# A change to a kernel

A Trainium2 kernel in Tile for eight cores. Each change is traced through the code before it is run; then its result is given, and at the end why.

## The inputs

From the reference program:

~~~python
kernel_name = 'mk_decoder_preln_d1_seqx_r4_97a3f2'
~~~

The reference program's inputs, by name, type and shape, before any split over the cores:

~~~text
x: bfloat16 [32, 112, 256]
ctx_1024: bfloat16 [32, 375, 256]
L0_attn_wq: bfloat16 [256, 8, 128]
L0_attn_wk: bfloat16 [256, 8, 128]
L0_attn_wv: bfloat16 [256, 8, 128]
L0_attn_wo: bfloat16 [8, 128, 256]
L0_ffn_w1: bfloat16 [1024, 256]
L0_ffn_b1: bfloat16 [1024]
L0_ffn_w2: bfloat16 [256, 1024]
L0_ffn_b2: bfloat16 [256]
~~~

## The kernel

This version passes the check below.

~~~python
import ml_dtypes
import numpy as np
import concourse.bass as bass
from concourse import mybir
BF = mybir.dt.bfloat16
F16 = mybir.dt.float16
F32 = mybir.dt.float32
I32 = mybir.dt.int32
ACT = mybir.ActivationFunctionType
ALU = mybir.AluOpType
AX = mybir.AxisListType
PSUM = bass.MemoryType.PSUM
NB, T, M, H, D, F = 4, 112, 256, 8, 128, 1024
SCHEDULE = (
    "7k 26a 27a 25a 29a 28a 30a 51b 52a 3k 0c 1a 31b 168c 97a 32a 239a 98a 240a 2b 1k 100a 169c 3a 101a 241a 33a "
    "242a 34a 102a 99a 265b 105a 122a 123c 170c 171a 193b 35a 4a 5c 103a 194a 106a 37a 172a 264b 243a 112a 7c 104a "
    "38a 41a 173b 6c 113a 108a 174a 36c 42a 43a 39a 114a 44a 109a 138a 115a 47a 185a 116a 45c 118a 183a 117a 176a "
    "175a 119c 121c 40a 177a 110a 67a 184a 46b 48c 180a 377a 186a 50c 107b 378b 344a 188a 49a 178a 311a 244a 111b "
    "53a 14a 245a 54b 11a 312b 55b 187b 247a 182b 246a 56b 120b 8a 254a 57b 190a 248a 58b 9b 65a 124a 345b 59b 125b "
    "60b 126b 192a 249c 61b 10a 256a 255a 127b 62b 17a 68a 128b 63a 129b 191b 130b 257a 64a 209a 66a 15b 195a 410a "
    "253c 258b 259b 18b 262c 196b 16a 261c 411b 197b 69a 131b 198b 132b 199b 133b 139a 200b 201b 202b 19a 12b 134a "
    "203b 250a 263c 204a 179b 70a 207a 20a 210a 205a 266a 71a 208a 135a 278a 267b 74a 136a 13a 189b 268b 181a 140a "
    "75a 269b 72a 137a 206a 76a 23a 270b 251b 73a 280a 143a 77a 24b 271b 80a 141a 211a 144a 81a 78a 142a 272b 260a "
    "145a 79a 82a 273b 6k 212a 146a 252b 274b 214a 83a 147a 213a 21a 281b 216a 215a 148a 84a 279b 275c 217a 86a 1k "
    "22a 151a 85a 276a 87a 1k 218a 277a 88a 152a 90a 149a 89b 282a 219a 150a 153a 91a 220a 222a 221b 154a 92a 283a "
    "157a 223a 94b 93b 284b 224a 228a 155a 287a 158a 95b 156a 285a 225a 159a 1k 96b 288a 161a 226a 286a 313b 3k "
    "227a 289a 162a 314b 290a 229a 163a 315b 160b 232a 316a 293a 230a 233a 165b 317d 294a 164b 318d 234a 291a 295a "
    "231b 166b 292a 296a 235b 319a 236b 310a 297a 167b 237b 298a 320a 346b 299a 321a 238b 303a 347b 300a 1k 348b "
    "322a 379b 349a 301a 304b 323a 380b 302a 381b 350a 351a 305a 382a 324a 352a 306a 307b 353a 383c 325a 340b 354a "
    "384c 326a 308b 327a 355a 329a 328a 385a 356a 309b 386b 330b 412a 387a 331c 357a 1k 388a 413a 332a 358b 373b "
    "389a 414a 333a 415a 359b 334a 390a 360b 416b 362b 391b 361a 417b 335b 336a 406b 418a 392b 363a 337a 341a 338b "
    "395a 393b 419a 364a 394a 420a 339b 365a 396b 421a 342a 366a 397c 422a 343a 398a 423a 368d 443a 399a 439b 367a "
    "424b 371d 445a 425b 400d 426b 428a 369a 427a 444a 401c 402d 372d 370a 374a 429b 404c 430c 375a 403d 447a 405c "
    "431a 376a 407a 446a 432a 448a 408a 433a 409a 449a 453a 434a 435a 450a 436a 440a 437a 454a 438a 441a 455a 451a "
    "442a 458a 452a 457a 460a 459a 456a 462a 461a "
)
SLOTS = (
    "01023145200341510602112230345364212516405327141123240011401153020403150041012240753641304225524161145206371642"
    "003006215130150213230420131534601103543220163520103424351263150014023514026130511450322412531061303024352"
)
def input_shard_spec():
    every = ("core_a", "core_b", "hbm")
    return {
        "x": (every, None, None),
        "ctx_1024": (every, None, None),
        "L0_ffn_w1": (every, None),
        "L0_ffn_w2": (None, every),
    }
def _pack(parts):
    where, at = {}, 0
    for k, v in parts.items():
        where[k] = (at, v.shape[1])
        at += v.shape[1]
    return np.concatenate(list(parts.values()), axis=1).astype(ml_dtypes.bfloat16), where
def _consts():
    pos = np.arange(T, dtype=np.float64)
    fr = 2500.0 ** (-np.arange(64, dtype=np.float64) / 64)
    rad = (pos[None, :] * fr[:, None]).astype(np.float32)
    cos = np.tile(np.cos(rad), (2, 1))
    sin = np.tile(np.sin(rad), (2, 1))
    i = np.arange(128)
    blk = np.zeros((128, 2), np.float32)
    blk[:64, 0] = 1
    blk[64:, 1] = 1
    tri, put = np.zeros((128, 56), np.float32), np.zeros((128, 2, T), np.float32)
    for r in (0, 64):
        tri[r:r + 56] = np.where(i[None, :56] > i[:56, None], np.float32(-1e30), np.float32(0))
        tri[r + 56] = -1e30
        for k in range(56):
            put[r + k, 0, k] = put[r + k, 1, 56 + k] = 1
        put[r + 56, 1, 0:56] = 1
    first = {"eye": np.eye(128, dtype=np.float32), "blk": blk}
    one = {
        "cos": cos,
        "sin": np.concatenate([sin, -sin], axis=1),
        "tri": tri,
        "put": put.reshape(128, -1),
    }
    bs = np.zeros((128, 4, T), np.float32)
    for c in range(4):
        bs[c, c] = 1
    bs[32] = 1
    two = {"bsel": bs.reshape(128, -1), "ones": np.ones((128, 128), np.float32)}
    return _pack(first), _pack(one), _pack(two)
class Op:
    def __init__(self, engs, fn, r, w, b):
        self.engs, self.fn, self.r, self.w, self.b = engs, fn, list(r), list(w), b
        self.deps, self.users = set(), set()
        self.eng = self.lead = None
class Buf:
    def __init__(self, make, res=None):
        self.make, self.res, self.tile, self.ops, self.held, self.slot = make, res, None, 0, False, 0
    def __call__(self):
        if self.tile is None:
            self.tile = self.make(self.slot) if self.res else self.make()
        return self.tile
class Plan:
    def __init__(self, limits):
        self.ops, self.last_w, self.readers, self.limits, self.at = [], {}, {}, dict(limits), {}
    def ready(self, key, t):
        self.at[key] = t
    def add(self, b, engs, fn, r=(), w=(), lead=None):
        o = Op(engs, fn, r, w, b)
        o.lead = lead
        for k in o.r + o.w:
            if k in self.last_w:
                o.deps.add(self.last_w[k])
        for k in o.w:
            o.deps.update(self.readers.get(k, ()))
        o.deps.discard(o)
        for k in o.r:
            self.readers.setdefault(k, []).append(o)
        for k in o.w:
            self.last_w[k] = o
            self.readers[k] = []
        o.bufs = list(dict.fromkeys(k[0] if isinstance(k, tuple) else k for k in o.r + o.w))
        o.bufs = [k for k in o.bufs if isinstance(k, Buf) and k.res]
        for k in o.bufs:
            k.ops += 1
        for d in o.deps:
            d.users.add(o)
        o.t0 = max([self.at.get(k, 0.0) for k in o.r] + [0.0])
        self.ops.append(o)
        return o
def dve(n, rate=1.0, ptr=0):
    return 65 + n / (0.96 * rate) + 61 * ptr
def act(n, psum=True, ptr=0):
    return (51 if psum else 93) + n / 1.2 + 93 * ptr
def pl2(n):
    return 60 + 1.98 * n
def pl1(n):
    return 1.04 * n
def pe(k, n):
    return k * max(30.0, n * 0.513)
def kernel(tc, ins, outs):
    nc = tc.nc
    out = outs[0]
    (tab0, where0), (tab1, where1), (tab2, where2) = _consts()
    ctab0 = nc.inline_tensor(tab0)
    ctab1 = nc.inline_tensor(tab1)
    ctab2 = nc.inline_tensor(tab2)
    mm = nc.tensor.matmul
    limits = {"p": 7, "eo": 4, "sq": 3, "AB": 8, "QK": 3, "rx": 2, "P": 6, "PT": 4, "OT": 4, "V": 8, "row": 6, "g4": 2,
              "hq": 4}
    with (
        tc.tile_pool(name="cst", bufs=1) as cst,
        tc.tile_pool(name="wk", bufs=1) as wk,
        tc.tile_pool(name="ps", bufs=1, space=PSUM) as ps,
    ):
        plan = Plan(limits)
        add = plan.add
        def const(shape, dt, name):
            return cst.tile(shape, dt, name=name)
        def bank(shape, dt=F32):
            return Buf(lambda i: ps.tile(shape, dt, tag="p%d" % i, name="p"), "p")
        def bank2(shape, dt=F32):
            return Buf(lambda i: ps.tile(shape, dt, tag="pp%d" % i, name="pp"), "pp")
        def buf(tag, shape, dt=BF):
            return Buf(lambda i: wk.tile(shape, dt, tag="%s%d" % (tag, i), name=tag), tag)
        def own(name, shape, dt=F32):
            return Buf(lambda: cst.tile(shape, dt, name=name))
        def copy(e, dst, src):
            {"dve": nc.vector.tensor_copy, "act": nc.scalar.copy, "pool": nc.gpsimd.tensor_copy}[e](dst, src)
        def V(e):
            return nc.vector if e == "dve" else nc.gpsimd
        x = const([T, NB, M], BF, "x")
        nc.sync.dma_start(out=x[:, 0], in_=ins["x"][0])
        ct0, ct1 = const([128, tab0.shape[1]], BF, "ct0"), const([128, tab1.shape[1]], BF, "ct1")
        nc.scalar.dma_start(out=ct0[:], in_=ctab0[:, :])
        raw, wf = {}, const([128, 512], BF, "wf")
        for k in ("wk", "wq", "wv"):
            raw[k] = const([128, 2, H, D], BF, "raw_" + k)
        cx, wo = const([125, NB, 3, M], BF, "cx"), const([128, H, M], BF, "wo")
        raw["b1"], raw["b2"] = const([4, 2, 128], BF, "raw_b1"), const([1, M], BF, "raw_b2")
        ct2 = const([128, tab2.shape[1]], BF, "ct2")
        for k, dst, src in (
            ("wk", raw["wk"][:, :, 0:4], ins["L0_attn_wk"].rearrange("(c p) h d -> p c h d", c=2)[:, :, 0:4]),
            ("x", x[:, 1:NB], ins["x"][1:NB].rearrange("b t m -> t b m")),
            ("wk", raw["wk"][:, :, 4:8], ins["L0_attn_wk"].rearrange("(c p) h d -> p c h d", c=2)[:, :, 4:8]),
            ("t1", ct1[:], ctab1[:, :]),
            ("wq", raw["wq"][:, :, 0:4], ins["L0_attn_wq"].rearrange("(c p) h d -> p c h d", c=2)[:, :, 0:4]),
            ("wq", raw["wq"][:, :, 4:8], ins["L0_attn_wq"].rearrange("(c p) h d -> p c h d", c=2)[:, :, 4:8]),
            ("wf", wf[:, 0:256], ins["L0_ffn_w1"][:, :]),
            ("wf", wf[:, 256:512].rearrange("p (c f) -> p c f", c=2), ins["L0_ffn_w2"].rearrange("(c p) f -> p c f", p=128)),
            ("wv", raw["wv"][:], ins["L0_attn_wv"].rearrange("(c p) h d -> p c h d", c=2)),
            ("t2", ct2[:], ctab2[:, :]),
            ("cx", cx[:], ins["ctx_1024"].rearrange("b (c p) m -> p b c m", p=125)),
            ("wo", wo[:], ins["L0_attn_wo"].rearrange("h d m -> d h m")),
            ("b1", raw["b1"][:], ins["L0_ffn_b1"].rearrange("(g c p) -> c g p", g=2, c=4)),
            ("b2", raw["b2"][:], ins["L0_ffn_b2"].rearrange("(o m) -> o m", o=1)),
        ):
            nc.sync.dma_start(out=dst, in_=src)
        for k, t in (("x0", 2370), ("t0", 2920), ("wk0", 3660), ("x", 4180), ("wk1", 4970), ("t1", 5430), ("wq0", 6230), ("wq1", 7020), ("wf", 7600),
                     ("wv", 9000), ("t2", 9500), ("cx", 11900), ("wo", 13500), ("b1", 13600), ("b2", 13700)):
            plan.ready(k, t)
        wv = raw["wv"][:].rearrange("p c h d -> p c (h d)")
        def C(name, rows=128):
            t, w_ = (ct0, where0) if name in where0 else (ct1, where1) if name in where1 else (ct2, where2)
            a, w = w_[name]
            return t[0:rows, a:a + w]
        eye = C("eye")
        eyeT = eye[0:T, 0:T]
        cosb = C("cos").unsqueeze(1).broadcast_to([128, 8, T])
        sinb = C("sin").rearrange("p (e t) -> p e t", e=2).unsqueeze(1).broadcast_to([128, 4, 2, T])
        tri, put = C("tri").unsqueeze(1).broadcast_to([128, 4, 56]), C("put").rearrange("p (k t) -> p k t", k=2)
        blk, bsel, ones = C("blk"), C("bsel"), C("ones")
        nhalf = const([128, 1], F32, "nhalf")
        nc.vector.memset(nhalf[:], -0.5)
        n128 = const([128, T], BF, "n128")
        nc.vector.memset(n128[:], -128.0)
        zero = const([128, 256], BF, "zero")
        nc.gpsimd.memset(zero[:], 0.0)
        spare = ps.tile([128, 256], F32, tag="spare", name="spare")
        def idle(n):
            for _ in range(n):
                mm(spare[:], zero[:, 0:128], zero[:], start=True, stop=True)
        b1r = const([128, 2, 128], BF, "b1r")
        nc.vector.memset(b1r[:], 0.0)
        nc.vector.memset(b1r[32:33], 128.0)
        perm = {}
        for k in ("wk", "wq"):
            perm[k] = const([128, 2, 2, H, 64], BF, k + "p")
            for u in range(2):
                for e_ in range(2):
                    def f(e, k=k, e_=e_, u=u):
                        copy(e, perm[k][:, :, e_, u * 4:u * 4 + 4], raw[k][:, :, u * 4:u * 4 + 4, e_ * 64:(e_ + 1) * 64])
                    add(0, {"dve": 198, "act": act(512, False), "pool": pl1(512)}, f, [k + str(u)], [(k + "p", u, e_)])
        wmine = const([128, 512], BF, "wmine")
        wall = const([128, 8, 512], BF, "wall")
        def quant(dst, dkey, src, skey, n, shape, back):
            big = False
            a = buf("big", shape) if big else own("qa" + skey, shape, BF)
            f = buf("big", shape, F16) if big else own("qf" + skey, shape, F16)
            add(1, {"dve": dve(n, 4)}, lambda e: nc.vector.tensor_scalar(a()[:], src, -2.0, 127.0 / 64, ALU.max, ALU.min),
                [skey], [a])
            for s, d, dk, v1, v2 in ((a, f, f, 64.0, 1536.0), (f, dst, dkey, -1536.0, back)):
                o0, o1 = (ALU.mult, ALU.add) if d is f else (ALU.add, ALU.mult)
                def g(e, s=s, d=d, v1=v1, v2=v2, o0=o0, o1=o1):
                    V(e).tensor_scalar(d()[:] if isinstance(d, Buf) else d, s()[:], v1, v2, o0, o1)
                add(1, {"dve": dve(n, 4), "pool": 150 + 0.85 * n}, g, [s], [dk])
        wq_ = own("wfq", [128, 512], BF)
        quant(wq_, wq_, wf[:], "wf", 512, [128, 512], 1.0 / 64)
        quant(b1r[0:4], "b1r", raw["b1"][:], "b1", 256, [4, 2, 128], 0.25)
        b2q = own("b2q", [1, M], BF)
        quant(b2q, b2q, raw["b2"][:], "b2", 256, [1, M], 0.25)
        pw = bank([128, 4, 128], BF)
        def f(e):
            for k in range(4):
                nc.tensor.transpose(pw()[:, k, :], wq_()[:, k * 128:(k + 1) * 128], eye)
        add(0, {"pe": pe(4, 128)}, f, [wq_, "t0"], [pw])
        add(0, {"dve": 331, "act": 478}, lambda e: copy(e, wmine[:], pw()[:].rearrange("p k f -> p (k f)")), [pw], ["wmine"])
        net = {}
        def f(e):
            net["w"] = net["cc"].remote_dma_broadcast_einops(wall[:], wmine[:], remote_sem=net["cc"].sems[2 * NB],
                                                             repeat="R p f -> S p R f")
        add(0, {"pool": 60}, f, ["wmine"], ["wsent"])
        add(0, {"net": 2950}, lambda e: net["cc"].wait_inc(net["cc"].sems[2 * NB], net["w"], acquire=[wall[:]]),
            ["wsent"], ["wall"])
        pc, corr = bank([T, M]), own("corr", [T, M])
        def f(e):
            for c in range(8):
                mm(pc()[:], n128[:], wall[:, c, 256:512], start=(c == 0), stop=False)
            mm(pc()[:], ones[0:1, 0:T], b2q()[:], start=False, stop=True)
        add(1, {"pe": pe(9, 256)}, f, ["wall", b2q, "t2"], [pc])
        def f(e):
            if e == "act":
                nc.scalar.activation(corr()[:], pc()[:], ACT.Copy, scale=1.0 / 16)
            else:
                nc.vector.tensor_scalar(corr()[:], pc()[:], 1.0 / 16, None, ALU.mult)
        add(1, {"dve": 331, "act": 264}, f, [pc], [corr])
        pb, b1c = bank([128, 2, 4]), own("b1c", [128, 2, 4])
        def f(e):
            for g_ in range(2):
                mm(pb()[:, g_, :], b1r[:, g_, :], bsel.rearrange("p (c t) -> p c t", c=4)[:, :, 0], start=True, stop=True)
        add(1, {"pe": pe(2, 112)}, f, ["b1r", "t2"], [pb])
        add(1, {"dve": 75, "act": 70}, lambda e: copy(e, b1c()[:], pb()[:]), [pb], [b1c])
        mine = [const([T, M], BF, "mine%d" % b) for b in range(NB)]
        every = {(b, hf): const([(64, 48)[hf], 8, M], BF, "every%d%d" % (b, hf)) for b in range(NB) for hf in range(2)}
        eye16 = const([T, T], F16, "eye16")
        low16, one16 = const([T, 128], F16, "low16"), const([T, 2, T], F16, "one16")
        nc.gpsimd.memset(low16[:], 0.0)
        nc.gpsimd.memset(low16[0:1], -1536.0)
        nc.gpsimd.memset(one16[:], 1.0)
        add(1, {"dve": 95, "pool": 220}, lambda e: V(e).tensor_scalar(eye16[:], eyeT, 16.0, 0.0, ALU.mult, ALU.add), ["t0"], ["eye16"])
        def transposed(b, dst, src):
            p = bank([128, 2, T], BF)
            def f(e):
                for c in range(2):
                    nc.tensor.transpose(p()[:, c, :], src()[:, c * 128:(c + 1) * 128], eyeT)
            add(b, {"pe": pe(2, T)}, f, [src, "t0"], [p])
            add(b, {"dve": 181, "act": 238}, lambda e: copy(e, dst()[:], p()[:]), [p], [dst])
        def stats(b, tag, xin, xkey):
            st, mv, ve = own("st%s%d" % (tag, b), [T, 6]), own("mv%s%d" % (tag, b), [T, 2]), own("ve%s%d" % (tag, b), [T, 1])
            junk = buf("row", [T, M])
            def f(e):
                if e == "act":
                    nc.scalar.activation(junk()[:], xin(), ACT.Copy, accum_out=st()[:, 0:1])
                    nc.scalar.activation(junk()[:], xin(), ACT.Square, accum_out=st()[:, 1:2])
                else:
                    nc.vector.bn_stats(st()[:], xin())
            lead = add(b, {"dve": 335, "dve2": 335, "act": 2 * (act(256, False) + 93)}, f, [xkey], [st, junk])
            def f(e):
                if e != "pool":
                    nc.vector.bn_aggr(mv()[:], st()[:])
                    return
                mean, a = mv()[:, 0:1], st()
                nc.gpsimd.tensor_scalar(mean, a[:, 0:1], 1.0 / M, 0.0, ALU.mult, ALU.add)
                nc.gpsimd.tensor_tensor(a[:, 2:3], mean, a[:, 0:1], ALU.mult)
                nc.gpsimd.tensor_tensor(a[:, 3:4], a[:, 1:2], a[:, 2:3], ALU.subtract)
                nc.gpsimd.tensor_scalar(ve()[:], a[:, 3:4], 1.0 / M, 1e-5, ALU.mult, ALU.add)
            add(b, {"dve": 75, "dve2": 75, "pool": 900}, f, [st], [mv, ve], lead=lead)
            def f(e):
                if e != "sp":
                    V(e).tensor_scalar(ve()[:], mv()[:, 1:2], 1.0, 1e-5, ALU.mult, ALU.add)
            add(b, {"dve": 69, "pool": 151, "sp": 0}, f, [mv], [ve], lead=lead)
            return mv, ve
        def rsqrt(b, tag, ve):
            rs = own("rs%s%d" % (tag, b), [T, 1])
            add(b, {"pool": 505}, lambda e: nc.gpsimd.tensor_tensor(rs()[:], ve()[:], nhalf[0:T], ALU.pow), [ve], [rs])
            return rs
        def batch(b):
            xk = "x" if b else "x0"
            mv, ve = stats(b, "a", lambda: x[:, b, :], xk)
            xc = buf("row", [T, M])
            add(b, {"dve": 196}, lambda e: nc.vector.tensor_scalar(xc()[:], x[:, b, :], mv()[:, 0:1], None, ALU.subtract),
                [xk, mv], [xc])
            xT = own("xT%d" % b, [128, 2, T], BF)
            transposed(b, xT, xc)
            rot, sqs, leads = {}, {}, {}
            for nm in ("wk", "wq"):
                eo, sq = buf("eo", [128, 4, 2, T]), buf("sq", [128, 4, 2, T])
                A, B = buf("AB", [128, 4, 2, T]), buf("AB", [128, 4, 2, T])
                lead = None
                for u in range(2):
                    p = bank([128, 2, 2, T])
                    def f(e, p=p, u=u, nm=nm):
                        for pp in range(2):
                            pr = u * 2 + pp
                            for e_ in range(2):
                                for c in range(2):
                                    mm(p()[:, pp, e_, :],
                                       perm[nm][:, c, e_, 2 * pr:2 * pr + 2, :].rearrange("p h d -> p (h d)"),
                                       xT()[:, c, :], start=(c == 0), stop=(c == 1))
                    add(b, {"pe": pe(8, T)}, f, [xT, (nm + "p", u, 0), (nm + "p", u, 1)], [p])
                    o = add(b, {"act": act(448), "dve": dve(448)}, lambda e, p=p, eo=eo, u=u: copy(e, eo()[:, 2 * u:2 * u + 2], p()[:]),
                            [p], [(eo, u)], lead=lead)
                    lead = lead or o
                ek = [(eo, 0), (eo, 1)]
                def f(e, eo=eo, sq=sq):
                    if e == "act":
                        nc.scalar.square(sq()[:], eo()[:])
                    else:
                        V(e).tensor_tensor(sq()[:], eo()[:], eo()[:], ALU.mult)
                add(b, {"act": act(896, False), "dve": 535, "pool": 1831}, f, ek, [sq])
                two = {"dve": 535, "pool": 1831}
                add(b, two, lambda e, A=A, eo=eo: V(e).tensor_tensor(
                    A()[:].rearrange("p a e t -> p (a e) t"), eo()[:].rearrange("p a e t -> p (a e) t"), cosb, ALU.mult),
                    ek + ["t1"], [A])
                add(b, two, lambda e, B=B, eo=eo: V(e).tensor_tensor(B()[:], eo()[:], sinb, ALU.mult), ek + ["t1"], [B])
                if nm == "wk":
                    add(b, two, lambda e, A=A, B=B: V(e).tensor_tensor(A()[:], A()[:], B()[:, :, ::-1, :], ALU.add), [B], [A])
                rot[nm], sqs[nm] = (A, B), sq
                def f(e, sq=sq):
                    if e != "sp":
                        V(e).tensor_tensor(sq()[:, :, 0], sq()[:, :, 0], sq()[:, :, 1], ALU.add)
                leads[nm] = add(b, {"dve": 298, "pool": 947, "sp": 0}, f, [], [sq])
            (Qa, Qb), Ak = rot["wq"], rot["wk"][0]
            ss = bank([T, 2, H])
            for n, w in ((1, "wk"), (0, "wq")):
                def f(e, n=n, w=w):
                    both = e == "pe3"
                    for pr in range(4):
                        for e_ in range(2 if both else 1):
                            mm(ss()[:, n, 2 * pr:2 * pr + 2], sqs[w]()[:, pr, e_, :], blk, start=(e_ == 0),
                               stop=(e_ == 1 or not both))
                add(b, {"pe": 4 * 57, "pe2": 4 * 57, "pe3": 8 * 57}, f, [sqs[w], "t0"], [(ss, n)], lead=leads[w])
            xs, ep = own("xs%d" % b, [T, 17]), own("ep%d" % b, [T, 1])
            y, t = own("y%d" % b, [T, 17]), own("t%d" % b, [T, 17])
            y2 = own("y2%d" % b, [T, 17])
            ts, stt = nc.vector.tensor_scalar, nc.vector.scalar_tensor_tensor
            add(b, {"dve": 69, "pool": 151}, lambda e: V(e).tensor_scalar(ep()[:], ve()[:], 128e-6, 0.0, ALU.mult, ALU.add),
                [ve], [ep])
            add(b, {"dve": 75, "pool": 160, "act": 100}, lambda e: copy(e, xs()[:, 16:17], ve()[:]), [ve], [(xs, 1)])
            add(b, {"dve": 142}, lambda e: ts(xs()[:, 0:16], ss()[:].rearrange("p a h -> p (a h)"), ep()[:], None, ALU.add),
                [(ss, 0), (ss, 1), ep], [(xs, 0)])
            steps = [
                (78, lambda: ts(y()[:].bitcast(I32), xs()[:].bitcast(I32), 1, None, ALU.logical_shift_right)),
                (78, lambda: ts(y()[:].bitcast(I32), y()[:].bitcast(I32), -1.0, float(0x5F3759DF), ALU.mult, ALU.add)),
            ]
            for it in range(2):
                d = (y, y2)[it]
                steps += [
                    (86, lambda: nc.vector.tensor_tensor(t()[:], y()[:], y()[:], ALU.mult)),
                    (86, lambda: stt(t()[:], t()[:], -0.5, xs()[:], ALU.mult, ALU.mult)),
                    (86, lambda d=d: stt(d()[:], t()[:], 1.5, y()[:], ALU.add, ALU.mult)),
                ]
            lead = None
            for k, (c, do) in enumerate(steps):
                def f(e, k=k, do=do):
                    if e == "dve":
                        do()
                    elif e == "pool":
                        nc.gpsimd.tensor_tensor(y2()[:], xs()[:], nhalf[0:T].broadcast_to([T, 17]), ALU.pow)
                o = add(b, {"pool": 3052, "dve": c} if k == 0 else {"sp": 0, "dve": c}, f, [(xs, 0), (xs, 1)], [y, t, y2], lead=lead)
                lead = lead or o
            rx, rr = buf("rx", [T, H, 64]), bank([128, 4, T], BF)
            add(b, {"act": 520, "dve": 335, "pool": 600}, lambda e: copy(
                e, rx()[:], y2()[:, 8:16].unsqueeze(2).broadcast_to([T, H, 64])), [y2], [rx])
            def f(e):
                for pr in range(4):
                    nc.tensor.transpose(rr()[:, pr, :], rx()[:, 2 * pr:2 * pr + 2, :].rearrange("p h d -> p (h d)"), eyeT)
            add(b, {"pe": pe(4, T)}, f, [rx, "t0"], [rr])
            K = buf("QK", [128, 4, 2, T])
            add(b, {"dve": 535}, lambda e: V(e).tensor_tensor(
                K()[:], Ak()[:], rr()[:].unsqueeze(2).broadcast_to([128, 4, 2, T]), ALU.mult), [Ak, rr], [K])
            Vt = [buf("V", [T, 4, D]) for _ in range(2)]
            for hf in range(2):
                p = bank([T, 512])
                def f(e, p=p, hf=hf):
                    for c in range(2):
                        mm(p()[:], xT()[:, c, :], wv[:, c, hf * 512:(hf + 1) * 512], start=(c == 0), stop=(c == 1))
                add(b, {"pe": pe(2, 512)}, f, [xT, "wv"], [p])
                def f(e, p=p, hf=hf):
                    d = Vt[hf]()[:].rearrange("p h d -> p (h d)")
                    if e == "act":
                        nc.scalar.activation(d, p()[:], ACT.Copy, scale=y2()[:, 16:17])
                    else:
                        nc.vector.tensor_scalar(d, p()[:], y2()[:, 16:17], None, ALU.mult)
                add(b, {"act": act(512, True, 1), "dve": dve(512, 1, 1)}, f, [p, y2], [Vt[hf]])
            nm, bias = [[own("%s%d%d" % (k, b, par), [T, 4]) for par in range(2)] for k in ("nm", "bias")]
            sm, ri = [[own("%s%d%d" % (k, b, par), [T, 4]) for par in range(2)] for k in ("sm", "ri")]
            P = [buf("P", [T, 4, T]) for _ in range(2)]
            bk = [bank([T, 4, T]) for _ in range(2)]
            def f(e):
                for hf in range(2):
                    for par in range(2):
                        r = slice(par * 64, par * 64 + 64)
                        mm(bk[par]()[:, :, hf * 56:hf * 56 + 56], put[r, hf, :], tri[r], start=(hf == 0), stop=False)
                for pr in range(4):
                    for e_ in range(2):
                        for q, eq in ((Qa, e_), (Qb, 1 - e_)):
                            for par in range(2):
                                r0 = par * 64
                                mm(bk[par]()[:, pr, :], q()[r0:r0 + 64, pr, eq, :], K()[r0:r0 + 64, pr, e_, :], start=False,
                                   stop=(pr == 3 and e_ == 1 and q is Qb))
            add(b, {"pe": pe(2, 224) + pe(16, T) + 220}, f, [Qa, Qb, K, "t1"], bk)
            for par in range(2):
                add(b, {"dve": dve(448)}, lambda e, par=par: nc.vector.tensor_reduce(
                    nm[par]()[:], bk[par]()[:], AX.X, ALU.max, negate=True), [bk[par]],
                    [nm[par]])
                add(b, {"dve": 75, "pool": 159}, lambda e, par=par: V(e).tensor_tensor(
                    bias[par]()[:], nm[par]()[:], y2()[:, 0:8].rearrange("p (a b) -> p b a", b=2)[:, par], ALU.mult),
                    [nm[par], y2], [bias[par]])
            for par in range(2):
                for pr in range(4):
                    add(b, {"act": 424}, lambda e, par=par, pr=pr: nc.scalar.activation(
                        P[par]()[:, pr, :], bk[par]()[:, pr, :], ACT.Exp, bias=bias[par]()[:, pr:pr + 1],
                        scale=y2()[:, 2 * pr + par:2 * pr + par + 1], accum_out=sm[par]()[:, pr:pr + 1]),
                        [bias[par], bk[par], y2], [(P[par], pr), (sm[par], pr), "exp%d" % b])
                add(b, {"dve": 94}, lambda e, par=par: nc.vector.reciprocal(ri[par]()[:], sm[par]()[:]),
                    [(sm[par], pr) for pr in range(4)], [ri[par]])
                add(b, {"pool": 889, "dve": 531}, lambda e, par=par: V(e).tensor_tensor(
                    P[par]()[:], P[par]()[:], ri[par]()[:].unsqueeze(2).broadcast_to([T, 4, T]), ALU.mult),
                    [ri[par]], [(P[par], pr) for pr in range(4)])
            OT = [buf("OT", [128, 4, T]) for _ in range(2)]
            for par in range(2):
                p, PT = bank([T, 4, T], BF), buf("PT", [T, 4, T])
                def f(e, p=p, par=par):
                    for pr in range(4):
                        nc.tensor.transpose(p()[:, pr, :], P[par]()[:, pr, :], eyeT)
                add(b, {"pe": pe(4, T)}, f, [(P[par], pr) for pr in range(4)] + ["t0"], [p])
                add(b, {"dve": 298, "act": 424}, lambda e, p=p, PT=PT: copy(e, PT()[:], p()[:]), [p], [PT])
                p = bank([128, 4, T])
                def f(e, p=p, par=par, PT=PT):
                    for k in range(4):
                        mm(p()[:, k, :], Vt[k // 2]()[:, (2 * k + par) % 4, :], PT()[:, k, :], start=True, stop=True)
                add(b, {"pe": pe(4, T)}, f, [PT] + Vt, [p])
                add(b, {"act": act(448), "dve": dve(448)}, lambda e, p=p, par=par: copy(e, OT[par]()[:], p()[:]), [p], [OT[par]])
            po = bank([T, M])
            lead = None
            for par in range(2):
                def f(e, par=par):
                    if e == "pe" and par == 0:
                        mm(po()[:], eyeT, x[:, b, :], start=True, stop=False)
                    for k in range(4):
                        mm(po()[:], OT[par]()[:, k, :], wo[:, 2 * k + par, :], start=(e != "pe" and par + k == 0),
                           stop=(par == 1 and k == 3))
                o = add(b, {"pe": pe(5 - par, 256), "pe2": pe(4, 256)}, f, [OT[par], "wo", xk, "t0"], [po], lead=lead)
                lead = lead or o
            x1 = own("x1%d" % b, [T, M])
            def f(e):
                if e == "act":
                    nc.scalar.copy(x1()[:], po()[:])
                else:
                    stt(x1()[:], po()[:], 1.0, x[:, b, :], ALU.mult, ALU.add)
            add(b, {"act": 264, "dve": 335}, f, [po, xk], [x1], lead=lead)
            return x1
        def rest(b, x1):
            ts, stt = nc.vector.tensor_scalar, nc.vector.scalar_tensor_tensor
            pcx = bank([128, 2, 3, 128], BF)
            cT = own("cT%d" % b, [128, 2, 3, 125], BF)
            def f(e):
                for hc in range(2):
                    for c in range(3):
                        nc.tensor.transpose(pcx()[:, hc, c, 0:125], cx[:, b, c, hc * 128:(hc + 1) * 128],
                                            eye[0:125, 0:125])
            add(b, {"pe": pe(6, 128)}, f, ["cx", "t0"], [pcx])
            add(b, {"dve": 455, "act": 676}, lambda e: copy(e, cT()[:], pcx()[:, :, :, 0:125]), [pcx], [cT])
            mv2, ve2 = stats(b, "b", lambda: x1()[:], x1)
            rs2 = rsqrt(b, "b", ve2)
            xn, xnT = buf("row", [T, M]), buf("row", [128, 2, T])
            nb = own("nb%d" % b, [T, 1])
            def f(e):
                if e != "sp":
                    V(e).tensor_scalar(nb()[:], rs2()[:], mv2()[:, 0:1], -1.0, ALU.mult, ALU.mult)
            lead = add(b, {"sp": 0, "dve": 130, "pool": 250, "pool2": 250}, f, [mv2, rs2], [nb])
            def f(e):
                if e == "dve":
                    nc.vector.tensor_scalar(xn()[:], x1()[:], mv2()[:, 0:1], rs2()[:], ALU.subtract, ALU.mult)
                elif e == "pool":
                    nc.gpsimd.tensor_scalar(xn()[:], x1()[:], rs2()[:], nb()[:], ALU.mult, ALU.add)
                else:
                    nc.scalar.activation(xn()[:], x1()[:], ACT.Identity, scale=rs2()[:], bias=nb()[:])
            add(b, {"dve": 384, "act": act(256, False, 2), "act2": act(256, False, 2), "pool": 527}, f, [x1, mv2, rs2, nb], [xn],
                lead=lead)
            transposed(b, xnT, xn)
            ph = bank([125, 3, T])
            def f(e):
                for c in range(3):
                    for hc in range(2):
                        mm(ph()[:, c, :], cT()[:, hc, c, :], xnT()[:, hc, :], start=(hc == 0), stop=(hc == 1))
            add(b, {"pe": pe(6, T)}, f, [cT, xnT], [ph])
            g = buf("g4", [125, 3, T])
            add(b, {"act": 331}, lambda e: nc.scalar.activation(g()[:], ph()[:], ACT.Gelu_apprx_tanh), [ph, "gelu"], [g])
            p = bank([T, M])
            def f(e, p=p):
                for c in range(3):
                    mm(p()[:], g()[:, c, :], cx[:, b, c, :], start=(c == 0), stop=(c == 2))
            add(b, {"pe": pe(3, 256)}, f, [g, "cx"], [p])
            x2 = own("x2%d" % b, [T, M])
            add(b, {"dve": 335}, lambda e, p=p: stt(x2()[:], p()[:], 1.0, x1()[:], ALU.mult, ALU.add), [p, x1], [x2])
            mv3, ve3 = stats(b, "c", lambda: x2()[:], x2)
            rs3 = rsqrt(b, "c", ve3)
            nmean, fb = own("nmean%d" % b, [T, 1]), own("fb%d" % b, [T, 1])
            add(b, {"dve": 69, "pool": 151}, lambda e: V(e).tensor_scalar(nmean()[:], mv3()[:, 0:1], -1.0, 0.0, ALU.mult,
                                                                          ALU.add), [mv3], [nmean])
            add(b, {"dve": 130, "pool": 250}, lambda e: V(e).tensor_scalar(fb()[:], rs3()[:], nmean()[:], 96.0, ALU.mult, ALU.add),
                [rs3, nmean], [fb])
            xf, xqT = buf("row", [T, M], F16), buf("row", [128, 2, T])
            def f(e):
                if e == "act":
                    nc.scalar.activation(xf()[:], x2()[:], ACT.Identity, scale=rs3()[:], bias=fb()[:])
                else:
                    V(e).tensor_scalar(xf()[:], x2()[:], rs3()[:], fb()[:], ALU.mult, ALU.add)
            add(b, {"dve": 323, "act": act(256, False, 2), "pool": 527}, f, [x2, rs3, fb], [xf])
            pq = bank([128, 2, T])
            def f(e):
                mm(pq()[:], low16[:], one16[:], start=True, stop=False)
                for c in range(2):
                    mm(pq()[:, c, :], xf()[:, c * 128:(c + 1) * 128], eye16[:], start=False, stop=(c == 1))
            add(b, {"pe": pe(4, T)}, f, [xf, "eye16"], [pq])
            add(b, {"dve": dve(224)}, lambda e: ts(xqT()[:], pq()[:], -128.0, 127.0, ALU.max, ALU.min), [pq], [xqT])
            hq, ph1 = [buf("hq", [128, 4, T]) for _ in range(2)], [bank([128, 512]) for _ in range(2)]
            leads = []
            for g_ in range(2):
                def f(e, g_=g_):
                    biased = e in ("pe", "pe2")
                    if biased:
                        mm(ph1[g_]()[:, 0:4 * T], b1r[:, g_, :], bsel, start=True, stop=False)
                    for c in range(4):
                        for ic in range(2):
                            mm(ph1[g_]()[:, c * T:(c + 1) * T], wall[:, g_ * 4 + c, ic * 128:(ic + 1) * 128], xqT()[:, ic, :],
                               start=(not biased and ic == 0), stop=(ic == 1 and (c == 3 or not biased)))
                full, bare = pe(1, 448) + pe(8, T), pe(8, T)
                leads.append(add(b, {"pe": full, "pe2": full, "pe3": bare, "pe4": bare}, f, [xqT, "wall", "b1r", "t2"],
                                 [ph1[g_]]))
            for g_ in range(2):
                def f(e, g_=g_):
                    src, dst = ph1[g_]()[:, 0:4 * T], hq[g_]()[:]
                    flat = dst.rearrange("p c t -> p (c t)")
                    if e == "dve":
                        ts(flat, src, 128.0, 255.0, ALU.max, ALU.min)
                    elif e == "act":
                        nc.scalar.copy(flat, src)
                    elif e == "dve2":
                        nc.vector.tensor_tensor(dst, src.rearrange("p (c t) -> p c t", c=4),
                                                b1c()[:, g_].unsqueeze(2).broadcast_to([128, 4, T]), ALU.add)
                    else:
                        for c in range(4):
                            nc.scalar.activation(dst[:, c], src[:, c * T:(c + 1) * T], ACT.Identity, bias=b1c()[:, g_, c:c + 1])
                add(b, {"dve": dve(448), "act": act(448), "dve2": dve(448), "act2": 4 * act(T, True, 1)}, f,
                    [ph1[g_], b1c], [hq[g_]], lead=leads[g_])
                def f(e, g_=g_):
                    if e != "sp":
                        h_ = hq[g_]()[:]
                        ts(h_, h_, 128.0, 255.0, ALU.max, ALU.min)
                add(b, {"sp": 0, "dve": dve(448, 4), "dve2": dve(448, 4), "dve3": dve(448, 4)}, f, [], [hq[g_]], lead=leads[g_])
            x2c = own("x2c%d" % b, [T, M])
            add(b, {"dve": 331, "pool": 567}, lambda e: V(e).tensor_tensor(x2c()[:], x2()[:], corr()[:], ALU.add), [x2, corr],
                [x2c])
            p = bank([T, M])
            for g_ in range(2):
                def f(e, p=p, g_=g_):
                    for c in range(g_ * 4, g_ * 4 + 4):
                        mm(p()[:], hq[g_]()[:, c - g_ * 4, :], wall[:, c, 256:512], start=(c == 0), stop=(c == 7))
                add(b, {"pe": pe(4, 256)}, f, [hq[g_], "wall"], [p])
            add(b, {"dve": 335}, lambda e, p=p: stt(mine[b][:], p()[:], 1.0 / 16, x2c()[:], ALU.mult, ALU.add), [p, x2c],
                ["mine%d" % b])
        x1s = [batch(b) for b in range(NB)]
        tiny = const([1, 1], F32, "tiny")
        nc.vector.memset(tiny[:], 0.0)
        add(1, {"act": 1400}, lambda e: nc.scalar.activation(tiny[:], tiny[:], ACT.Gelu_apprx_tanh), ["exp%d" % b for b in range(NB)],
            ["gelu"])
        for b in range(NB):
            rest(b, x1s[b])
        with tc.collective(replica_groups=[list(range(8))], shared_outs=[e[:] for e in every.values()] + [wall[:]],
                           sems=2 * NB + 1) as cc:
            net["cc"] = cc
            incs, sent = {}, []
            for b in range(NB):
                def f(e, b=b):
                    for hf in range(2):
                        r = slice(hf * 64, (64, T)[hf])
                        sent.append((b, hf))
                        incs[b, hf] = cc.remote_dma_broadcast_einops(every[b, hf][:], mine[b][r], remote_sem=cc.sems[b * 2 + hf],
                                                                     repeat="R p f -> S p R f")
                add(b, {"pool": 120}, f, ["mine%d" % b], ["sent%d" % b])
                for hf in range(2):
                    add(b, {"net": 650}, lambda e: None, ["sent%d" % b], ["there%d%d" % (b, hf)])
                for hf in range(2):
                    add(b, {"net": 700}, lambda e: None, ["there%d%d" % (b, hf)], ["stored%d%d" % (b, hf)])
            order, slots = [], iter(SLOTS)
            for word in SCHEDULE.split():
                if word[-1] == "k":
                    order.append(Op({"pe": 0}, lambda e, n=int(word[:-1]): idle(n), (), (), 0))
                    continue
                o = plan.ops[int(word[:-1])]
                o.eng = list(o.engs)["abcd".index(word[-1])]
                order.append(o)
                for k in o.bufs:
                    if not k.held:
                        k.held, k.slot = True, int(next(slots))
            with tc.manual_schedule():
                for o in order:
                    o.fn(o.eng)
            for k in sent:
                cc.wait_inc(cc.sems[k[0] * 2 + k[1]], incs[k], acquire=[every[k][:]])
        for b, hf in sent:
            nc.sync.dma_start(out=out.rearrange("(r b) t m -> b t r m", b=NB)[b, hf * 64:(64, T)[hf]], in_=every[b, hf][:])
~~~

## The check

Each version is built for the chip and then run in the instruction-level simulator with its race detector on. The run must end, and the outputs must be finite and agree with the reference within bounds. A version can fail by a data race, a semaphore race, a deadlock, NaN or inf, wrong values, a read of memory that it has not written, or a refusal by the build. The simulator fills memory that was never written with NaN and refuses most reads of bytes that still belong to an earlier tile. Tile gives a tile its slot at its first write; tiles of one tag take their slots in the order in which the code first writes them, while other ready work may be reordered; a deadlock over slots is found when the kernel is built.

## Change 1, to the kernel above

~~~diff
--- before.py
+++ after.py
@@ -2,6 +2,7 @@
 import numpy as np
 import concourse.bass as bass
 from concourse import mybir
+from concourse.libnrt import ArmIdentity, fabric_of
 BF = mybir.dt.bfloat16
 F16 = mybir.dt.float16
 F32 = mybir.dt.float32
@@ -126,6 +127,8 @@
     return 65 + n / (0.96 * rate) + 61 * ptr
 def act(n, psum=True, ptr=0):
     return (51 if psum else 93) + n / 1.2 + 93 * ptr
+def engines(a, to):
+    return fabric_of(None).reachable_engines(a.rid, int(a.se_id), to.rid, int(to.se_id))
 def pl2(n):
     return 60 + 1.98 * n
 def pl1(n):
@@ -251,10 +254,10 @@
         add(0, {"dve": 331, "act": 478}, lambda e: copy(e, wmine[:], pw()[:].rearrange("p k f -> p (k f)")), [pw], ["wmine"])
         net = {}
         def f(e):
-            net["w"] = net["cc"].remote_dma_broadcast_einops(wall[:], wmine[:], remote_sem=net["cc"].sems[2 * NB],
+            net["w"] = net["cc"].remote_dma_broadcast_einops(wall[:], wmine[:], remote_sem=net["cc"].sems[NB],
                                                              repeat="R p f -> S p R f")
         add(0, {"pool": 60}, f, ["wmine"], ["wsent"])
-        add(0, {"net": 2950}, lambda e: net["cc"].wait_inc(net["cc"].sems[2 * NB], net["w"], acquire=[wall[:]]),
+        add(0, {"net": 2950}, lambda e: net["cc"].wait_inc(net["cc"].sems[NB], net["w"], acquire=[wall[:]]),
             ["wsent"], ["wall"])
         pc, corr = bank([T, M]), own("corr", [T, M])
         def f(e):
@@ -275,7 +278,7 @@
         add(1, {"pe": pe(2, 112)}, f, ["b1r", "t2"], [pb])
         add(1, {"dve": 75, "act": 70}, lambda e: copy(e, b1c()[:], pb()[:]), [pb], [b1c])
         mine = [const([T, M], BF, "mine%d" % b) for b in range(NB)]
-        every = {(b, hf): const([(64, 48)[hf], 8, M], BF, "every%d%d" % (b, hf)) for b in range(NB) for hf in range(2)}
+        every = [const([T, 8, M], BF, "every%d" % b) for b in range(NB)]
         eye16 = const([T, T], F16, "eye16")
         low16, one16 = const([T, 128], F16, "low16"), const([T, 2, T], F16, "one16")
         nc.gpsimd.memset(low16[:], 0.0)
@@ -613,17 +616,22 @@
             ["gelu"])
         for b in range(NB):
             rest(b, x1s[b])
-        with tc.collective(replica_groups=[list(range(8))], shared_outs=[e[:] for e in every.values()] + [wall[:]],
-                           sems=2 * NB + 1) as cc:
+        with tc.collective(replica_groups=[list(range(8))], shared_outs=[e[:] for e in every] + [wall[:]],
+                           sems=NB + 1) as cc:
             net["cc"] = cc
-            incs, sent = {}, []
+            sent = []
+            at = {a.logical: a.pa for a in (ArmIdentity(k, n=128) for k in range(128))}
             for b in range(NB):
                 def f(e, b=b):
-                    for hf in range(2):
-                        r = slice(hf * 64, (64, T)[hf])
-                        sent.append((b, hf))
-                        incs[b, hf] = cc.remote_dma_broadcast_einops(every[b, hf][:], mine[b][r], remote_sem=cc.sems[b * 2 + hf],
-                                                                     repeat="R p f -> S p R f")
+                    sent.append(b)
+                    for arm in tc.SwitchCoreId([mybir.EngineType.Pool], n=128):
+                        me = arm.logical % 8
+                        to = at[arm.logical - me]
+                        cc.remote_dma(every[b][:, me, :], mine[b][:], remote_sem=cc.sems[b], pid=to.pnc, routing_id=to.rid,
+                                      dma_engine_mask=engines(arm.pa, to))
+                        if me == 0:
+                            cc.wait_inc(cc.sems[b], sum(engines(at[arm.logical + r], to).bit_count() for r in range(8)),
+                                        acquire=[every[b][:]])
                 add(b, {"pool": 120}, f, ["mine%d" % b], ["sent%d" % b])
                 for hf in range(2):
                     add(b, {"net": 650}, lambda e: None, ["sent%d" % b], ["there%d%d" % (b, hf)])
@@ -643,7 +651,5 @@
             with tc.manual_schedule():
                 for o in order:
                     o.fn(o.eng)
-            for k in sent:
-                cc.wait_inc(cc.sems[k[0] * 2 + k[1]], incs[k], acquire=[every[k][:]])
-        for b, hf in sent:
-            nc.sync.dma_start(out=out.rearrange("(r b) t m -> b t r m", b=NB)[b, hf * 64:(64, T)[hf]], in_=every[b, hf][:])
+        for b in sent:
+            nc.sync.dma_start(out=out.rearrange("(r b) t m -> b t r m", b=NB)[b], in_=every[b][:])
~~~

### Trace

1. Hunks in order.
   - An import adds `ArmIdentity` and `fabric_of`.
   - A helper `engines(a, to)` returns a mask of reachable DMA engines.
   - The weight broadcast into `wall` moves from `sems[2 * NB]` (8) to `sems[NB]` (4).
   - `every` changes from eight tiles of 64 or 48 rows to four tiles `[112, 8, 256]`.
   - The collective declares `sems=NB + 1` and the new `shared_outs`.
   - The send becomes one `remote_dma` per core and batch inside `tc.SwitchCoreId`, and a `wait_inc` runs only in arms with `me == 0`.
   - The final waits on `incs` are removed.
   - The output becomes four DMAs on the sync queue, one per batch, all 112 rows each.

2. Semaphore indices. With NB = 4 there are five semaphores, 0 to 4. The batches use `cc.sems[b]`, so 0, 1, 2 and 3, and the weights use 4. Does any semaphore serve two streams? No: each batch has its own, and `wall` has the fifth. The send and the wait for `wall` both name `sems[NB]`, so that pair stays consistent.

3. Space. One row of a tile in `every` is 8 × 256 × 2 = 4096 bytes per partition, and four tiles give 16384. Before there were eight tiles at 4096 bytes each, 32768, since fewer rows do not reduce the per-partition cost. The reservation falls by 16 KiB, and the pool `cst` cannot overflow because of this hunk.

4. Shapes. `mine[b][:]` is `[112, 256]`, and `every[b][:, me, :]` is also `[112, 256]`, at free offset `me * 256` elements.
   - For me = 0 the offset is 0 bytes.
   - For me = 3 it is 1536.
   - For me = 7 it is 3584, ending at 4096.

   The eight slices are disjoint and inside the row. The output view `(r b) t m -> b t r m` with b fixed is `[112, 8, 256]`, matching `every[b][:]`. Both transfers are bf16 SBUF sources with partitions in dim 0. No bound is crossed.

5. Destination core. `to = at[arm.logical - me]`. For logical 0, me = 0 and the target is 0. For logical 5, me = 5 and the target is 0. For logical 127, me = 7 and the target is 120. Every group of eight therefore sends to its first core, and no line sends to the other seven. The old `remote_dma_broadcast_einops` with `repeat="R p f -> S p R f"` delivered to all of them, and it is gone for `every`.

6. Wait value. On the first core, the wait for batch b asks for the sum over r = 0..7 of the engine counts of each sender's mask. Each sender uses `engines(arm.pa, to)`, and the sum uses `engines(at[arm.logical + r], to)`, with arm.logical equal to the leader. For r = 5 that is the same pair of addresses, so the masks agree. Can a subset of senders meet the wait? If each engine in a mask posts one increment, the sum is reached only when all eight have completed. The Trainium skill says a DMA semaphore counts its participating engines and that only the full count means landed data. How this call counts under a mask is not printed, so no fault can be established there.

7. Deadlock. The leader's Pool queue now waits after sending batch 0, before its later Pool work. Do the senders need anything from the leader afterwards? Their only incoming data is `wall`, and the leader sends `wmine` far earlier, at op 30-something in the order (before any `mine0` exists). Cores 1 to 7 have no `wait_inc` in their arms, and they send all four batches. The leader's own slice is issued before its wait. No cycle closes.

8. Ordering on the leader. The removed block held the waits that acquired `every`. In its place `wait_inc(..., acquire=[every[b][:]])` covers the whole tile, including all eight slots, and the sync DMA reads that tile as a later tracked access. `mine[b]` is a constant tile, written once by the last operation of `rest`, so a send still reading it meets no rewrite. The race suspicion closes for the leader.

9. Who writes `every` on cores 1 to 7? The candidate writers are the remote sends, and by step 5 they all target the first core of the group. No memset of `every` exists, and `shared_outs` only declares the tile. The `wait_inc` for those cores is absent too, since it sits under `if me == 0`.

10. Who reads it there? `for b in sent: nc.sync.dma_start(out=..., in_=every[b][:])` stands outside the switch and carries no core condition, so all eight cores run it. On core 3, batch 0, the DMA copies 112 × 8 × 256 elements that nothing wrote, and so do batches 1 to 3. Those bytes carry the NaN fill, and `out` on core 3 becomes NaN throughout. Even its own slot 3 is empty, because its `mine` went to the leader.

11. Does any printed line restrict the judged output to the leader? `input_shard_spec` covers inputs only, and nothing printed names which core's `out` is compared. The passing code fills `out` on every core. On the leader alone the result is complete: 32 rows of batches, each from its sender. Which copies are inspected is left out, and this is the one way in which the version could still pass.

12. Weighing. Indices, space, counts and ordering on the leader close. The certain fact on every schedule is that seven cores store memory no one wrote. If all copies of `out` are checked, NaN appears in them at once. An alternative label is a read of unwritten memory, but that read is a plain copy whose visible effect is NaN in an output. The forecast is NaN in the outputs of the non-leading cores, with real room for a pass if only the first core's copy counts.

Verdict before the run: it produces NaN or inf (chance of passing: 42 in 100).

### Result

The version read memory that it had not written, or went out of bounds.

~~~text
concourse.bass_interp.WorkerFailure: Worker process crashed during simulation: 2 (exit code 1), 3 (exit code 1), 4 (exit code 1), 5 (exit code 1), 6 (exit code 1), 7 (exit code 1), 8 (exit code 1)
Worker 2 raised RuntimeError: Attempt to read data for sbuf tensor every0_152 (id: 30) accessed memory that's uninitialized
(The other workers' errors are in this exception's `raised`, and on stderr.)
~~~

## Trying a fix

Steps 9 and 10 found it: workers 2 to 8 are likely the seven non-leading cores, and the tensor of the message, `every0_152`, is the tile of batch 0 that the unconditional store reads there. The store has to run only where `me == 0`, the sole destination.

~~~diff
--- before.py
+++ after.py
@@ -652,4 +652,6 @@
                 for o in order:
                     o.fn(o.eng)
-        for b in sent:
-            nc.sync.dma_start(out=out.rearrange("(r b) t m -> b t r m", b=NB)[b], in_=every[b][:])
+        for arm in tc.SwitchCoreId([mybir.EngineType.Pool], n=128):
+            if arm.logical % 8 == 0:
+                for b in sent:
+                    nc.gpsimd.dma_start(out=out.rearrange("(r b) t m -> b t r m", b=NB)[b], in_=every[b][:])
~~~

Only the first core of each group reads `every`, after the join and the announced counts, so no core reads bytes that nobody sent to it. Tile sizes and semaphores stay as they were. The main risk is that the check also compares `out` of the other seven cores, which now stays unwritten. Empty arms and the mask counts are smaller risks. Chance of passing: 62 in 100.

The patched version passed the check.

The pass confirms that the seven cores' reads were the fault and that the check accepts `out` left unwritten there; the patched version was not run on a chip. The patch cures the fault and keeps the gather. It leaves seven copies of `out` unfilled, which the first kernel filled, and moves the stores from the sync queue to the Pool queue, which no run tested alone. Sending each slice to all eight cores would be another mend.

## Why change 1 failed

In this check SBUF must be written on a core before a DMA on that core reads it; the rule is the check's own, and a write on another core does not count. In the first kernel `remote_dma_broadcast_einops` pushed every slice to every receiver, so the store read written bytes on all eight cores. On a chip (not run), the seven cores in the failing version would likely store whatever bytes their SBUF held into copies that the check does not need.

The trace in hindsight. The trace found the cause in steps 5, 9 and 10, but predicted the wrong manifestation.

- Step 10, "`out` on core 3 becomes NaN throughout", and step 12, "NaN appears in them at once" and "a plain copy whose visible effect is NaN in an output": the simulator refused the read first.
- Step 11, "the one way in which the version could still pass": the seven reads fail whichever copy is judged. The patched version's pass shows that the other copies may stay unwritten.
- Step 7, "The leader's Pool queue now waits": the default `wait_inc` executes nothing and holds no engine. Its finding of no deadlock survives.
- Step 7, "op 30-something in the order": the weight send is op 19, and the schedule has it in `202b 19a`, far past the thirtieth word.

Step 6 left the mask counting open. The patched version's pass supports that count in the simulator.

To carry over. When an all-to-all push becomes a send to one core, check every later read of the receive buffer on the cores that no longer receive. If nothing else writes an SBUF buffer there, an unconditional store from it is refused at the read, whichever core's output is compared.
